# A change to a kernel

A Trainium2 kernel in raw Bass. Each change is traced through the code before it is run; then its result is given, and at the end why.

## The inputs

From the reference program:

~~~python
kernel_name = 'mk_macaron_d2_jaxref_r8_ffe9b1'
~~~

The reference program's inputs, by name, type and shape:

~~~text
L0_attn_x: float32 [4, 1024, 128]
L0_attn_W_in: float32 [128, 1056]
L0_attn_A_log: float32 [32]
L0_attn_dt_bias: float32 [32]
L0_attn_B_norm_bias: float32 [1, 64]
L0_attn_C_norm_bias: float32 [1, 64]
L0_attn_W_out: float32 [256, 128]
L0_ffn_Wg: float32 [128, 8]
L0_ffn_bg: float32 [8]
L0_ffn_W1: float32 [8, 128, 512]
L0_ffn_b1: float32 [8, 512]
L0_ffn_W2: float32 [8, 512, 128]
L0_ffn_b2: float32 [8, 128]
L1_attn_Wq: float32 [128, 128]
L1_attn_bq: float32 [128]
L1_attn_Wk: float32 [128, 128]
L1_attn_bk: float32 [128]
L1_attn_Wv: float32 [128, 128]
L1_attn_bv: float32 [128]
L1_attn_Wo: float32 [128, 128]
L1_attn_bo: float32 [128]
L1_ffn_base_w: float32 [128, 128]
L1_ffn_base_b: float32 [128]
L1_ffn_gate_w: float32 [10, 128]
L1_ffn_lora_A: float32 [8, 16, 128]
L1_ffn_lora_B: float32 [8, 128, 16]
~~~

## The kernel

This version passes the check below. Parts that the changes do not touch are left out, as marked.

~~~python
from contextlib import ExitStack
import numpy as np
import concourse.bass as bass
from concourse import mybir
ALU = mybir.AluOpType
ACT = mybir.ActivationFunctionType
F32 = mybir.dt.float32
F16 = mybir.dt.float16
I32 = mybir.dt.int32
AX_X = mybir.AxisListType.X
P = 128
D = 128
BATCHES, TIME = 4, 1024
TILES = BATCHES * TIME // P
BATCH_TILES = TIME // P
GROUP = 4
GROUPS = TILES // GROUP
# ... lines 18 to 21 left out
    def link(self, ins):
        ins.then_inc(self.sem, 1)
        self.n += 1
        self.eng.wait_ge(self.sem, self.base + self.n)
# ... lines 26 to 30 left out
class Core:
    def __init__(self, nc, ctx, x_in, consts):
# ... lines 33 to 37 left out
        self.rstd = ctx.enter_context(nc.sbuf_tensor("ln_rstd", [P, TILES], F32))
        self.tmp1 = ctx.enter_context(nc.sbuf_tensor("ln_tmp1", [P, TILES], F32))
        self.tmp2 = ctx.enter_context(nc.sbuf_tensor("ln_tmp2", [P, TILES], F32))
        self.minus_half = ctx.enter_context(nc.sbuf_tensor("minus_half", [P, 256], F32))
# ... lines 42 to 58 left out
    def sem(self, name):
        return self.ctx.enter_context(self.nc.semaphore(name))
# ... lines 61 to 80 left out
    def ln_stats(self, dve, chain, var_ready, rstd_ready):
# ... lines 82 to 97 left out
        rstd = self.rstd[:]
# ... lines 99 to 114 left out
    shape = [P, TILES, E]
# ... lines 116 to 130 left out
class ExpertRows:
    def __init__(self, core):
        nc, E, H = core.nc, Experts.E, Experts.H
# ... lines 134 to 139 left out
class Experts:
    E, H, HC = 8, 512, 4
    Y_SCALE = 4096.0
    TOP = 16384.0
    def __init__(self, core, ctx, a, consts, shared, layer):
        nc = core.nc
        self.consts, self.layer = consts, layer
        def sb(name, shape, dt=F32):
            return ctx.enter_context(nc.sbuf_tensor(f"experts{self.layer}_{name}", shape, dt))
        self.Wg, self.bg = a["L0_ffn_Wg"], a["L0_ffn_bg"]
        self.W1, self.b1, self.W2, self.b2 = a["L0_ffn_W1"], a["L0_ffn_b1"], a["L0_ffn_W2"], a["L0_ffn_b2"]
# ... lines 151 to 153 left out
        self.b2_all = sb("b2", [P, self.E, D])
# ... lines 155 to 174 left out
    def part(self, n):
# ... lines 176 to 189 left out
        self.core, nc = core, core.nc
# ... lines 191 to 225 left out
class Preparation:
    def __init__(self, core, ctx, w):
        self.core, self.w = core, w
        nc = self.nc = core.nc
        def sb(name, shape, dt=F32):
            return ctx.enter_context(nc.sbuf_tensor(f"prep_{name}", shape, dt))
# ... lines 232 to 246 left out
        self.scaled, self.high_ready, self.low_ready = sem("scaled"), sem("high_ready"), sem("low_ready")
# ... lines 248 to 255 left out
    def pool_ones(self, pool):
        g_ = self.nc.gpsimd
# ... lines 258 to 260 left out
    def pool_lows(self, pool):
        g_, w = self.nc.gpsimd, self.w
# ... lines 263 to 319 left out
def moe_ffn(core, tag, w, combine, after=None):
    core.next_stage()
    nc = core.nc
    v, s, t, g_ = nc.vector, nc.scalar, nc.tensor, nc.gpsimd
    E, HC = w.E, w.HC
# ... lines 325 to 330 left out
    with ExitStack() as ctx:
        def sb(name, shape, dt=F32):
            return ctx.enter_context(nc.sbuf_tensor(f"{tag}_{name}", shape, dt))
# ... lines 334 to 338 left out
        with ExitStack() as rctx:
            def rsb(name, shape, dt=F32):
                return rctx.enter_context(nc.sbuf_tensor(f"{tag}_{name}", shape, dt))
# ... lines 342 to 357 left out
            at = rsb("at", [P, 2, TILES])
# ... lines 359 to 371 left out
            dve_chain, var_ready, rstd_ready = sem("dve_chain"), sem("var_ready"), sem("rstd_ready")
            y_ready, y_turned, yT_ready, scored, logits_ready = (sem("y_ready"), sem("y_turned"), sem("yT_ready"),
# ... lines 374 to 380 left out
            with nc.Block() as block:
# ... lines 382 to 392 left out
                def _(sp):
# ... lines 394 to 401 left out
                    for q in range(4):
                        part = slice(q * TILES // 4, (q + 1) * TILES // 4)
# ... lines 404 to 410 left out
                def _(dve):
# ... lines 412 to 424 left out
                    def low_rows(g):
                        tiles = slice(g * GROUP, (g + 1) * GROUP)
# ... lines 427 to 429 left out
                    def take_logits(g):
                        tiles = slice(g * GROUP, (g + 1) * GROUP)
# ... lines 432 to 517 left out
                def _(pe):
                    def turn(g):
                        pe.wait_ge(y_ready, g + 1)
# ... lines 521 to 552 left out
                def _(act):
# ... lines 554 to 556 left out
                    s.activation(core.warm[:], core.minus_half[:, 0:1], ACT.Exp).then_inc(core.passed, 1)
                    if prep:
                        prep.act_bias(act)
                    for g in range(GROUPS):
                        act.wait_ge(y_ready, g + 1)
# ... lines 562 to 567 left out
                    s.activation(gap[:, 1], gap[:, 0], ACT.Exp).then_inc(exp_ready, 1)
                    if prep:
                        prep.act_scale(act)
        SC = w.scales
        with ExitStack() as ectx:
            def esb(name, shape, dt=F32):
                return ectx.enter_context(nc.sbuf_tensor(f"{tag}_{name}", shape, dt))
# ... lines 575 to 581 left out
            ps_o = ectx.enter_context(nc.psum_tensor(f"{tag}_ps_o", [P, 2, 512], F32))
# ... lines 583 to 591 left out
            with nc.Block() as block:
# ... lines 593 to 657 left out
                def _(act):
                    s.copy(ident16[:], core.ident[:]).then_inc(ident_ready, 1)
                    s.activation(core.warm[:], core.minus_half[:, 0:1], ACT.Gelu).then_inc(core.passed, 1)
# ... lines 661 to 666 left out
                    def gelu(i):
                        e = owners[i]
                        for c in range(HC):
# ... lines 670 to 673 left out
                            s.activation(hT[:, i % 2, c, :], ps_h[:, i % 2, c, :], ACT.Gelu,
                                         bias=w.b1T[:, bass.ds(e * HC + c, 1)], scale=SC[:, 6:7]).then_inc(h_ready, 1)
# ... lines 676 to 684 left out
                def _(dve):
                    owners = load_owners(dve)
                    def halves(i):
                        if i >= 2:
                            dve.wait_ge(out_done, i - 1)
                        for n in range(2):
                            part = slice(n * HC // 2, (n + 1) * HC // 2)
# ... lines 692 to 695 left out
                            v.scalar_tensor_tensor(h16[:, i % 2, 1, part], hT[:, i % 2, part], SC[:, 5:6],
                                                   h16[:, i % 2, 0, part], ALU.mult, ALU.subtract).then_inc(low_ready, 1)
# ... lines 698 to 722 left out
def interleave(streams):
    waiting = []
    def put(order, start, stream):
        at = next(stream, None)
        if at is not None:
            waiting.append((start + at, order, start, stream))
# ... lines 729 to 734 left out
class Uses:
    GAP = 0.1
    def __init__(self, banks, full, free, streams):
        self.banks, self.full, self.free, self.place, self.taken = banks, full, free, {}, 0
        self.streams = streams = {name: (start + 1e-4 * n, steps) for n, (name, (start, steps)) in enumerate(streams.items())}
        self.moves, self.move = {name: [] for name in streams}, {}
        read, at, moved = [0.0] * len(banks), {name: 0 for name in streams}, {name: 0.0 for name in streams}
# ... lines 742 to 757 left out
    def at(self, name, step):
        return self.streams[name][0] + step + max([0.0] + [move for write, move in self.moves[name] if write <= step])
    def moving(self, name, stream):
        for step in stream:
            yield self.at(name, step) if not isinstance(step, tuple) else self.streams[name][0] + step[0] + self.move[step[1]]
# ... lines 763 to 769 left out
    def written(self, ins, key):
        ins.then_inc(self.full[self.place[key] % len(self.banks)], 1)
    def wait(self, eng, key):
        n, b = divmod(self.place[key], len(self.banks))
        eng.wait_ge(self.full[b], n + 1)
        return self.banks[b]
    def read(self, ins, key):
        ins.then_inc(self.free[self.place[key] % len(self.banks)], 1)
# ... lines 778 to 789 left out
RMS_EPS = 1e-6
# ... lines 791 to 813 left out
def ssm(core, tag, a, consts, combine):
    core.next_stage()
    nc = core.nc
    NT, H, N, R, PD = BATCH_TILES, 32, 64, 2, 8
    DI = H * PD
    XR = DI * R
    K_X, K_V, SLOTS, RAW = 7, 5, 12, 288
    SCALE = float((N * R) ** -0.5)
    W_in, W_out = a["L0_attn_W_in"], a["L0_attn_W_out"]
    DP = W_in.shape[1]
    v, s_, t_, g_ = nc.vector, nc.scalar, nc.tensor, nc.gpsimd
    with ExitStack() as ctx:
        def sb(name, shape, dt=F32):
            return ctx.enter_context(nc.sbuf_tensor(f"{tag}_{name}", shape, dt))
# ... lines 828 to 831 left out
        sums = sb("sums", [P, 8, P])
        shift = sb("shift", [P, 2, P])
        masks = sb("masks", [P, 4, BLOCK])
        A_b = sb("A_b", [P, H])
        bias_b = sb("bias_b", [P, H])
        norm_b = sb("norm_b", [P, 3, N])
        y = sb("y", [P, GROUP, D])
        yT = sb("yT", [P, NT * P])
# ... lines 840 to 848 stand in the diff
        outp = sb("outp", [P, SLOTS, 8, H])
        xw = sb("xw", [P, SLOTS, K_X, H])
        X = sb("X", [P, 2, K_X, XR])
        near = sb("near", [P, 2, 4, R, BLOCK])
        far = sb("far", [P, 2, R, P - BLOCK])
        Y6 = sb("Y6", [P, 6, DI])
        ysum = sb("ysum", [P, DI])
        u = sb("u_out", [P, 2, DI])
        usq = sb("usq", [P, DI])
        uT = sb("uT", [P, 2, 2, P])
        uss = sb("uss", [P, 2])
        ums = sb("ums", [P, 2])
        urs = sb("urs", [P, 2])
        bct = sb("bct", [P, 2, 2, P])
        state = sb("state", [P, 2, DI])
        bank = ctx.enter_context(nc.psum_tensor(f"{tag}_ps", [P, 4, 512], F32))
# ... lines 865 to 872 stand in the diff
        def slots(g):
            return slice(g % 3 * GROUP, g % 3 * GROUP + GROUP)
        def before(g):
            return (g - 3) * GROUP + GROUP
        PERIOD, NORM = 12, 28
        FIRST = 99.5
        K = [FIRST + PERIOD * n for n in range(TILES)]
        C_AT = [K[b * NT] - (58 if b else 50) for b in range(BATCHES)]
        G_AT = [C_AT[g // 2] - (46 if g % 2 else 68 if g else 49.5) for g in range(GROUPS)]
# ... lines 882 to 895 left out
        uses = Uses([ring[:, i, :] for i in range(4)], [sem(f"full{i}") for i in range(4)], [sem(f"free{i}") for i in range(4)], streams)
        def moving(name, stream):
            return 0, uses.moving(name, stream)
        def tile_columns(j):
            return slice(j * P, (j + 1) * P)
        def wait_inputs(eng, n):
# ... lines 902 to 904 left out
            eng.wait_ge(S["w_ready"], g + 1)
        with nc.Block() as block:
            @block.sync
            def _(sp):
                for dst, src in ((win[:], W_in), (wout[:], W_out.rearrange("(i p) d -> p i d", p=P)),
# ... lines 910 to 915 left out
                    sp.dma_start(dst, src).then_inc(S["loaded"], 16)
            @block.tensor
            def _(pe):
                def project(g):
                    yield NORM + 6
                    pe.wait_ge(S["y_ready"], g + 1)
                    ps = uses.take(pe, ("g", g, "y"))
                    for j in range(GROUP):
                        ins = t_.transpose(ps[:, tile_columns(j)], y[:, j, :], core.ident[:])
                    uses.written(ins, ("g", g, "y"))
                    for j in range(GROUP):
                        yield NORM + 10 + 1.5 * j
                        uses.wait_read(pe, ("g", g, "y"))
                        pe.wait_ge(S["loaded"], LOADS)
                        ps = uses.take(pe, ("g", g, j))
                        uses.written(t_.matmul(ps[:, 0:RAW], yT[:, tile_columns(g % 2 * GROUP + j)], win[:, DI + XR:DP],
                                               start=True, stop=True), ("g", g, j))
# ... lines 933 to 941 left out
                def coefficients(b):
                    for n in range(4):
                        yield 13 + 1.3 * n
                        pe.wait_ge(S["coef_in"], b + 1)
# ... lines 946 to 953 left out
                    thm = flat(sm["thm"][:])
# ... lines 955 to 962 left out
                    vn = flat(sm["vn"][:])
# ... lines 964 to 966 left out
                def turn(n):
                    yield -18
                    pe.wait_ge(S["rot_ready"], n // GROUP + 1)
# ... lines 970 to 976 left out
                def dots(n):
                    yield -14
                    uses.wait_read(pe, ("t", n))
                    if n:
                        pe.wait_ge(S["near_ready"], n)
                        pe.wait_ge(S["far_ready"], n)
                    for r in range(R):
                        if r:
                            yield -13
                            pe.wait_ge(S["s_done"], 2 * n + 1)
# ... lines 987 to 993 left out
                        ins.then_inc(S["s_done"], 1)
# ... lines 995 to 1004 left out
                def near_level(n, o, k, x, r, start, stop):
                    for m in range(0, P, BLOCK):
                        rows = slice(m, m + BLOCK)
                        ins = t_.matmul(o[rows], near[rows, n % 2, k, r, :], weighed(n, x, r, rows), start=start, stop=stop,
                                        skip_group_check=True)
                    return ins
                def levels(n):
                    yield 0
                    pe.wait_ge(S["near_ready"], n + 1)
                    pe.wait_ge(S["far_ready"], n + 1)
# ... lines 1015 to 1021 stand in the diff
                            near_level(n, ps_o[0][:, 0:DI], k, k, r, k == 0 and r == 0, k == 1 and r == 1)
                    for r in range(R):
                        ins = near_level(n, ps_o[0][:, DI:], 2, 2, r, r == 0, r == 1)
# ... lines 1025 to 1031 stand in the diff
                            t_.matmul(ps_o[2][m + 32:m + 64, 0:DI], far[m:m + 32, n % 2, r, 0:32],
                                      weighed(n, 5, r, slice(m, m + 32)), start=(r == 0), stop=(r == 1), skip_group_check=True)
                    for r in range(R):
                        ins = t_.matmul(ps_o[1][64:128, DI:], far[0:64, n % 2, r, 32:96], weighed(n, 4, r, slice(0, 64)),
                                        start=(r == 0), stop=(r == 1), skip_group_check=True)
                    ins.then_inc(S["o_done"], 1)
                    pe.wait_ge(S["state_ready"], n + 1)
                    t_.matmul(ps_o[2][:, DI:], flat(bct[:, n % 2, 1:2, :]), state[:, n % 2, :], start=True, stop=True,
                              skip_group_check=True).then_inc(S["o_done"], 1)
# ... lines 1041 to 1060 left out
            def _(act):
                def project(g):
                    b, h = g // 2, g % 2
                    tiles = slice(h * GROUP, (h + 1) * GROUP)
                    yield NORM + 4
                    act.wait_ge(S["rstd"], 2 * g + 2)
                    if g:
                        uses.wait(act, ("g", g - 1, "y"))
                    for j in range(GROUP):
                        n = slice(g * GROUP + j, g * GROUP + j + 1)
                        ins = s_.activation(y[:, j, :], core.x[:, g * GROUP + j, :], ACT.Identity, bias=core.tmp1[:, n], scale=core.rstd[:, n])
                    ins.then_inc(S["y_ready"], 1)
                    yield NORM + 8, ("g", g, "y")
                    ps = uses.wait(act, ("g", g, "y"))
                    if g >= 2:
                        uses.wait(act, ("x", g - 2, 5))
                    uses.read(s_.copy(yT[:, h * GROUP * P:(h + 1) * GROUP * P], ps), ("g", g, "y"))
                    for j in range(GROUP):
                        yield NORM + 12 + 1.5 * j, ("g", g, j)
                        ps = uses.wait(act, ("g", g, j))
# ... lines 1081 to 1092 stand in the diff
                        yield 1.3 * n + 2, ("x", g, k)
                        ps = uses.wait(act, ("x", g, k))
                        if g >= 3:
                            act.wait_ge(S["u_ready"], before(g))
                        if k < 4:
                            ins = s_.activation(zx[:, base + k, 0:512], ps, ACT.Silu)
                        else:
                            two = slice(base + 2 * (k - 4), base + 2 * (k - 4) + 2)
                            ins = s_.activation(zx[:, two, 512:768], ps.rearrange("p (t c) -> p t c", t=2), ACT.Silu)
                        uses.read(ins, ("x", g, k))
                def coefficients(b):
                    yield 1.6
                    act.wait_ge(S["dt_in_ready"], b + 1)
                    s_.activation(sm["e"][:], sm["u"][:], ACT.Exp).then_inc(S["dt_exp"], 1)
                    if b == 0:
                        act.wait_ge(S["loaded"], LOADS)
                        s_.activation(A_b[:], A_b[:], ACT.Exp).then_inc(S["A_ready"], 1)
                    act.wait_ge(S["lam_in_ready"], b + 1)
                    s_.activation(sm["el"][:], sm["lam"][:], ACT.Exp, scale=-1.0).then_inc(S["lam_exp"], 1)
# ... lines 1112 to 1129 stand in the diff
                            for j in range(3):
                                bc = raw[:, t, j * N:(j + 1) * N]
                                ins = s_.mul(bc, bc, rs[:, t * 3 + j:t * 3 + j + 1])
                        ins.then_inc(S["bc_scaled"], 1)
                    yield 24.4
                    act.wait_ge(S["r_ready"], b + 1)
                    s_.activation(sm["sin"][:], sm["ang"][:], ACT.Sin).then_inc(S["sin_ready"], 1)
                    s_.activation(sm["cos"][:], sm["ang"][:], ACT.Sin, scale=0.5).then_inc(S["sin_ready"], 1)
                    act.wait_ge(S["sin_ready"], 4 * b + 2)
                    s_.activation(sm["cos"][:], sm["cos"][:], ACT.Square).then_inc(S["sin_ready"], 1)
                    act.wait_ge(S["sin_ready"], 4 * b + 3)
                    s_.activation(sm["cos"][:], sm["cos"][:], ACT.Copy, bias=1.0, scale=-2.0).then_inc(S["sin_ready"], 1)
                def copy_turned(n):
                    yield -16, ("t", n)
                    ps = uses.wait(act, ("t", n))
                    if n >= 2:
                        act.wait_ge(S["o_done"], 3 * (n - 1))
                    uses.read(s_.copy(bct[:, n % 2].rearrange("p j t -> p (j t)"), ps[:, 0:2 * P]), ("t", n))
                def far_levels(n):
                    yield -10.8
                    act.wait_ge(S["near_ready"], n + 1)
                    if n >= 2:
                        act.wait_ge(S["o_done"], 3 * (n - 1))
                    s_.copy(far[0:96, n % 2], ps_s[0:96, n % 2, :, BLOCK:]).then_inc(S["far_ready"], 1)
                def square(n):
# ... lines 1155 to 1160 left out
                    s_.activation(usq[:], u[:, n % 2, :], ACT.Square, accum_out=uss[:, n % 2:n % 2 + 1]).then_inc(S["uss_ready"], 1)
# ... lines 1162 to 1172 left out
            def _(pool):
# ... lines 1174 to 1178 left out
                def norm(g):
# ... lines 1180 to 1184 left out
                    g_.tensor_tensor(half, even, odd, ALU.subtract).then_inc(chain.sem, 1)
                    g_.tensor_tensor(mean, even, odd, ALU.add).then_inc(chain.sem, 1)
                    chain.n += 2
                    chain.link(g_.tensor_tensor(var, core.stats[:, ts, 2], core.stats[:, ts, 5], ALU.add))
                    chain.link(g_.tensor_tensor(half, half, half, ALU.mult))
                    g_.tensor_scalar(mean, mean, -0.5, None, ALU.mult).then_inc(chain.sem, 1)
                    g_.tensor_scalar(half, half, 0.25, None, ALU.mult).then_inc(chain.sem, 1)
                    chain.n += 2
                    chain.link(g_.tensor_scalar(var, var, 1.0 / D, LN_EPS, ALU.mult, ALU.add))
                    chain.link(g_.tensor_tensor(var, var, half, ALU.add))
                    g_.tensor_tensor(core.rstd[:, ts], var, core.minus_half[:, 0:GROUP], ALU.pow).then_inc(S["rstd"], 1)
                    pool.wait_ge(S["rstd"], 2 * g + 1)
# ... lines 1197 to 1204 stand in the diff
                    if n >= 2:
                        pool.wait_ge(S["o_done"], 3 * (n - 1))
                    q, shape = n % SLOTS, [P, K_X - K_V, H, 16]
                    g_.tensor_tensor(X[:, n % 2, K_V:].rearrange("p k (h d) -> p k h d", h=H),
                                     zx[:, q, 256:768].rearrange("p (h d) -> p h d", h=H).unsqueeze(1).broadcast_to(shape),
                                     xw[:, q, K_V:].unsqueeze(3).broadcast_to(shape), ALU.mult).then_inc(S["x2_ready"], 1)
                def sum_up(n):
                    yield 9.8
# ... lines 1213 to 1216 left out
                    g_.tensor_tensor(u[:, n % 2, :], ysum[:], zx[:, n % SLOTS, 0:256], ALU.mult).then_inc(S["u_ready"], 1)
                def inverse_rms(n):
# ... lines 1219 to 1221 left out
                    g_.tensor_scalar(ums[:, m], uss[:, m], 1.0 / DI, RMS_EPS, ALU.mult, ALU.add).then_inc(S["ums_ready"], 1)
# ... lines 1223 to 1225 left out
                    g_.tensor_tensor(urs[:, m], ums[:, m], core.minus_half[:, 0:1], ALU.pow).then_inc(S["urs_ready"], 1)
                interleave([(K[n], weigh(n)) for n in range(TILES)] + [(K[n], sum_up(n)) for n in range(TILES)] +
                           [(K[n], inverse_rms(n)) for n in range(TILES)] + [(G_AT[g], fetch(g)) for g in range(GROUPS)] +
                           [(G_AT[g], norm(g)) for g in range(GROUPS)] + [(C_AT[b], coefficients(b)) for b in range(BATCHES)])
                core.clear(pool)
            @block.vector
            def _(dve):
                chain = Chain(dve, S["dve_chain"])
                T3 = [P, NT, H]
                c = {n: x[:] for n, x in sm.items()}
                bc3 = raw[:, :, 0:3 * N].rearrange("p t (j n) -> p t j n", j=3)
                def take(g):
# ... lines 1238 to 1249 stand in the diff
                        for j in range(GROUP):
                            uses.wait_read(dve, ("g", g, j))
                    dve.wait_ge(S["loaded"], LOADS)
# ... lines 1253 to 1261 stand in the diff
                        chain.link(v.tensor_scalar(A_b[:], A_b[:], -1.0, None, ALU.mult))
# ... lines 1263 to 1282 stand in the diff
                        dve.wait_ge(S["bc_scaled"], 2 * b + h + 1)
                        chain.link(v.tensor_tensor(raw[:, tiles, 0:3 * N], raw[:, tiles, 0:3 * N], norm_b[:].rearrange("p j n -> p (j n)")
                                                   .unsqueeze(1).broadcast_to([P, GROUP, 3 * N]), ALU.mult))
                    yield 20.9, ("c", b, "ang")
                    ps = uses.wait(dve, ("c", b, "ang"))
                    chain.link(v.tensor_scalar(flat(c["turn"]), ps[:, 0:256], 1.0 / TWO_PI, ROUND_MAGIC, ALU.mult, ALU.add))
                    chain.link(v.tensor_scalar(c["turn"], c["turn"], ROUND_MAGIC, None, ALU.subtract))
                    yield 22.5, ("c", b, "ang")
# ... lines 1291 to 1294 left out
                    v.tensor_scalar(c["ang"], c["ang"], PI_F32, -PI_F32, ALU.min, ALU.max).then_inc(S["r_ready"], 1)
                    for h in range(2):
                        g = 2 * b + h
                        tiles = slice(h * GROUP, (h + 1) * GROUP)
                        yield 25 + 3 * h, ("c", b, "vn")
                        ps = uses.wait(dve, ("c", b, "vn"))
                        vn = ps[:, h * P:(h + 1) * P].rearrange("p (t h) -> p t h", t=GROUP)
                        dve.wait_ge(S["leafx_ready"], g + 1)
                        uses.wait_read(dve, ("c", b, h))
                        uses.wait_read(dve, ("c", b, 2 + h))
                        if g >= 3:
                            dve.wait_ge(S["x_ready"], before(g))
                            dve.wait_ge(S["x2_ready"], before(g))
# ... lines 1308 to 1311 left out
                        ins = v.tensor_tensor(c["w"][:, tiles], c["g"][:, tiles], vn, ALU.add)
                        if h:
                            uses.read(ins, ("c", b, "vn"))
                            uses.wait_read(dve, ("c", b, "vn"))
                        else:
                            chain.link(ins)
                        chain.link(v.tensor_tensor(w[:, :, 2:6, :], outp[:, slots(g), 1:5, :], c["w"][:, tiles].unsqueeze(2)
                                                   .broadcast_to([P, GROUP, 4, H]), ALU.mult))
# ... lines 1320 to 1347 stand in the diff
                    if n >= 2:
                        dve.wait_ge(S["o_done"], 3 * (n - 1))
                    shape = [P, 4, R, BLOCK]
                    v.tensor_tensor(near[:, n % 2], ps_s[:, n % 2, :, 0:BLOCK].unsqueeze(1).broadcast_to(shape),
                                    masks[:].unsqueeze(2).broadcast_to(shape), ALU.mult).then_inc(S["near_ready"], 1)
                def weigh(n):
                    yield -15.5
                    wait_inputs(dve, n)
                    if n >= 2:
                        dve.wait_ge(S["o_done"], 3 * (n - 1))
# ... lines 1358 to 1361 left out
                def states(n):
                    i, now, then = n % NT, state[:, n % 2, :], state[:, (n + 1) % 2, :]
                    if i == 0:
                        yield -3
                        if n >= 2:
                            dve.wait_ge(S["o_done"], 3 * (n - 1))
# ... lines 1368 to 1370 left out
                    if i:
                        yield 0.5
                        dve.wait_ge(S["o_done"], 3 * n)
# ... lines 1374 to 1376 left out
                    yield 2.6, ("st", n)
                    ps = uses.wait(dve, ("st", n))
                    if i:
                        uses.read(v.tensor_tensor(then, then, ps[:, 0:DI], ALU.add), ("st", n))
                    else:
                        if n:
                            dve.wait_ge(S["o_done"], 3 * n)
                        uses.read(v.tensor_copy(then, ps[:, 0:DI]), ("st", n))
# ... lines 1385 to 1403 stand in the diff
                    v.tensor_tensor(ysum[:], Y6[:, 0], Y6[:, 1], ALU.add).then_inc(S["summed_up"], 1)
                def finish(n):
                    yield 23.5, ("r", n)
                    ps = uses.wait(dve, ("r", n))
                    dve.wait_ge(S["urs_ready"], n + 1)
                    xt = core.x[:, n, :]
                    uses.read(v.scalar_tensor_tensor(xt, ps[:, 0:D], urs[:, n % 2:n % 2 + 1], xt, ALU.mult, ALU.add), ("r", n))
# ... lines 1411 to 1413 left out
                for i in range(3):
                    v.memset(ps_o[i], 0.0).then_inc(S["dve_chain"], 1)
                v.memset(bank[:, 3, :], 0.0).then_inc(S["dve_chain"], 1)
                chain.n += 4
                dve.wait_ge(chain.sem, chain.n)
                dve.sem_inc(S["zeroed"], 1)
                interleave([(K[n], scale(n)) for n in range(TILES)] +
# ... lines 1421 to 1427 stand in the diff
    def __init__(self):
        H = TIME // 2
        low = [[(0, 0, H, 0)], [(1, P, H - P, 0), (3, 3 * P, P, H - P)], [(2, 2 * P, 2 * P, 0)]]
        high = [[(kb, H, H, 0)] for kb in range(4)] + [[(kb + 4, q0 + H, width, at) for kb, q0, width, at in piece] for piece in low]
        self.pieces = (low, high)
        self.works, self.flushes, self.last_work, self.steps = [], {}, {}, GROUPS * 4
        for s in range(self.steps):
# ... lines 1435 to 1471 left out
class LastWeights:
    LOADS = 16 * 15
    def __init__(self, core, ctx, a, consts):
        nc, self.a, self.consts = core.nc, a, consts
        def sb(name, shape):
            return ctx.enter_context(nc.sbuf_tensor(f"last_{name}", shape, F32))
# ... lines 1478 to 1484 left out
        self.bias = sb("bias", [P, 4 * D])
        self.order = sb("order", [P, self.E])
        self.tri = sb("tri", [P, P])
        self.loaded = core.sem("last_loaded")
# ... lines 1489 to 1491 left out
    def load(self, sp):
        a, rows = self.a, self.rows
        for n, x in enumerate("qkvo"):
            sp.dma_start(rows[:, n, :], a[f"L1_attn_W{x}"]).then_inc(self.loaded, 16)
            sp.dma_start(self.bias[:, n * D:(n + 1) * D], a[f"L1_attn_b{x}"].unsqueeze(0).broadcast_to([P, D])).then_inc(self.loaded, 16)
        for dst, src in ((rows[:, 4, :], a["L1_ffn_base_w"]), (rows[:, 5, :], a["L1_ffn_lora_A"].rearrange("e r d -> (e r) d")),
# ... lines 1498 to 1501 left out
            sp.dma_start(dst, src).then_inc(self.loaded, 16)
def layer1(core, tag, a, out, weights, combine):
    core.next_stage()
    nc = core.nc
    NH, DK, HG, SPLIT = 16, 8, 4, 4
    SCALE = float(1.0 / np.sqrt(DK * 2.0) / 1.5)
    UNIT = 64.0
    VW, VP = DK + 1, 32
    H = TIME // 2
    ET, RANK, _ = a["L1_ffn_lora_A"].shape
    E = a["L1_ffn_gate_w"].shape[0]
    PSLOTS = 14
    v, s_, t_, g_ = nc.vector, nc.scalar, nc.tensor, nc.gpsimd
    cut = Scores()
    NW = len(cut.works)
    with ExitStack() as ctx:
        def sb(name, shape, dt=F32):
            return ctx.enter_context(nc.sbuf_tensor(f"{tag}_{name}", shape, dt))
# ... lines 1520 to 1522 left out
        wcat, lB, wqkv, wo, base_b, bias, order, tri = (weights.wcat, weights.lB, weights.wqkv, weights.wo, weights.base_b,
# ... lines 1524 to 1533 left out
        ss, rn, rt = (sb(n, [P, GROUP * 2 * NH]) for n in ("ss", "rn", "rt"))
# ... lines 1535 to 1543 left out
        bank = ctx.enter_context(nc.psum_tensor(f"{tag}_ps", [P, 5, 512], F32))
        bank2 = ctx.enter_context(nc.psum_tensor(f"{tag}_ps2", [P, 3, 512], F32))
        ps_s = [bank[:, 0:2, :], bank[:, 2:4, :]]
        ps_o = bank[:, 4, :]
# ... lines 1548 to 1550 left out
        S = {n: sem(n) for n in names}
# ... lines 1552 to 1570 left out
        uses = Uses([bank2[:, i, :] for i in range(3)], [sem(f"full{i}") for i in range(3)], [sem(f"free{i}") for i in range(3)], streams)
        with nc.Block() as block:
            @block.tensor
            def _(pe):
# ... lines 1575 to 1618 left out
                def scores():
                    for w, (s, visits) in enumerate(cut.works):
# ... lines 1621 to 1633 left out
                        ins.then_inc(S["s_done"], 1)
# ... lines 1635 to 1661 left out
                def project(g):
                    yield 1
                    pe.wait_ge(S["o_done"], 4 * g + 4)
                    turn(("e", g, "o"), O[:, g % 2])
                    yield 5
                    uses.wait_read(pe, ("e", g, "o"))
                    multiply(("e", g, "out"), oT, wo[:], D)
                def turn_weights():
                    pe.wait_ge(weights.loaded, weights.LOADS)
# ... lines 1671 to 1685 left out
            def _(act):
                def lora(i, g):
# ... lines 1688 to 1704 left out
                    s_.activation(flat(left[i][:]), flat(left[i][:]), ACT.Exp).then_inc(S[f"exp{i}"], 1)
                def heads(g):
# ... lines 1707 to 1713 left out
                    if g:
                        act.wait_ge(S["ss_ready"], g)
                    s_.activation(sq[:], qk[:, g % 2], ACT.Square).then_inc(S["squared"], 1)
                    yield 19
                    act.wait_ge(S["ss_ready"], g + 1)
                    if g:
                        act.wait_ge(S["qn_ready"], g)
                    s_.activation(rn[:], ss[:], ACT.Ln).then_inc(S["act_chain"], 1)
                    act.wait_ge(S["act_chain"], g + 1)
                    s_.activation(rn[:], rn[:], ACT.Exp, scale=-0.5).then_inc(S["norm_ready"], 1)
                    for j in range(GROUP):
                        yield 33.8 + 1.2 * j, ("p", g, j)
                        b, at = g // 2, (g % 2 * GROUP + j) * P
# ... lines 1727 to 1729 left out
                def exps():
                    for w, (s, visits) in enumerate(cut.works):
                        yield BEGIN + w
                        act.wait_ge(S["s_done"], w + 1)
                        if w >= PSLOTS:
                            before, read = cut.works[w - PSLOTS]
                            act.wait_ge(S["pv_done"], cut.flushes[before, read[-1][0]])
                        for i, n, width in cut.runs[w]:
                            s_.activation(probs[:, w % PSLOTS, i:i + n, 0:width], ps_s[w % 2][:, i:i + n, 0:width], ACT.Exp,
                                          scale=SCALE / (UNIT * UNIT)).then_inc(S["e_done"], 1)
                def project(g):
                    yield 3, ("e", g, "o")
                    ps = uses.wait(act, ("e", g, "o"))
                    if g:
                        uses.wait(act, ("e", g - 1, "out"))
                    uses.read(s_.copy(oT[:], ps), ("e", g, "o"))
# ... lines 1746 to 1758 left out
            def _(pool):
                chain = Chain(pool, S["pool_chain"])
                def norm(i, g):
# ... lines 1762 to 1769 left out
                    g_.tensor_tensor(half, even, odd, ALU.subtract).then_inc(chain.sem, 1)
                    g_.tensor_tensor(mean, even, odd, ALU.add).then_inc(chain.sem, 1)
# ... lines 1772 to 1774 left out
                    g_.tensor_scalar(mean, mean, 0.5, None, ALU.mult).then_inc(chain.sem, 1)
                    g_.tensor_scalar(half, half, 0.25, None, ALU.mult).then_inc(chain.sem, 1)
# ... lines 1777 to 1779 left out
                    g_.tensor_tensor(core.rstd[:, ts], var, core.minus_half[:, 0:GROUP], ALU.pow).then_inc(S[f"rstd{i}"], 1)
                def heads(g):
# ... lines 1782 to 1786 left out
                    for n in range(2):
                        qn = qk[:, g % 2].rearrange("p j (n h d) -> p j n h d", n=2, d=DK)[:, :, n]
                        for m in range(2):
                            g_.tensor_copy(split[:, :, n, :, m if n == 0 else 2 * m, :], qn).then_inc(S["hi_ready"], 1)
# ... lines 1791 to 1812 left out
            def _(dve):
# ... lines 1814 to 1917 left out
                    v.tensor_scalar(ss[:], ss[:], 1e-16, None, ALU.max).then_inc(S["ss_ready"], 1)
# ... lines 1919 to 1964 left out
                        dve.sem_inc(S["o_done"], 1)
                def project(g):
                    xg = core.x[:, group(g), :]
                    yield 6.8, ("e", g, "out")
                    ps = uses.wait(dve, ("e", g, "out"))
                    uses.read(v.scalar_tensor_tensor(xg, ps.rearrange("p (j d) -> p j d", j=GROUP), 0.5, xg, ALU.mult, ALU.add), ("e", g, "out"))
                    uses.wait_read(dve, ("e", g, "out"))
                    chain.link(v.tensor_tensor(xg, xg, bias[:, 3 * D:4 * D].unsqueeze(1).broadcast_to([P, GROUP, D]), ALU.add))
                    count(2, g)
# ... lines 1974 to 1993 left out
        core = Core(nc, ctx, a["L0_attn_x"], consts)
# ... lines 1995 to 2033 left out
~~~

## The check

Each version is built for the chip and then run in the instruction-level simulator with its race detector on. The run must end, and the outputs must be finite and agree with the reference within bounds. A version can fail by a data race, a semaphore race, a deadlock, NaN or inf, wrong values, a read of memory that it has not written, or a refusal by the build. The simulator fills memory that was never written with NaN and refuses most reads of bytes that still belong to an earlier tile.

## Change 1, to the kernel above

~~~diff
--- before.py
+++ after.py
@@ -840,9 +840,10 @@
         zx = sb("zx", [P, SLOTS, DI + XR])
         raw = sb("raw", [P, NT, RAW])
         rot = sb("rot", [P, SLOTS, 3, N])
-        scratch = sb("scratch", [P, GROUP * 3 * N])
+        part = [sb(f"part{i}", [P, GROUP, 3, N]) for i in range(2)]
         sm = {n: sb(n, [P, NT, H]) for n in ("u", "e", "dt", "lam", "g", "vn", "w", "ld", "ldf", "thm", "ang",
                                              "turn", "sin", "cos", "leafx", "el")}
+        squares = sb("squares", [P, 2, 3, N])
         dtm = sb("dtm", [P, NT])
         ss = sb("ss", [P, NT * 3])
         rs = sb("rs", [P, NT * 3])
@@ -865,8 +866,8 @@
         ring = ctx.enter_context(nc.psum_tensor(f"{tag}_ring", [P, 4, 512], F32))
         ps_o = [bank[:, i, :] for i in range(3)]
         ps_s = bank[:, 3, :].rearrange("p (s r l) -> p s r l", s=2, r=R)
-        names = ("loaded dve_chain pool_chain rstd y_ready A_ready zeroed squared summed dt_in_ready dt_exp lam_in_ready lam_exp "
-                 "ln_done ss_ready rs_ready bc_scaled coef_in leafx_ready r_ready sin_ready w_ready rot_ready s_done near_ready far_ready "
+        names = ("loaded dve_chain pool_chain rstd y_ready A_ready zeroed summed0 summed1 dt_in_ready dt_exp lam_in_ready lam_exp el_done "
+                 "ln_done lam_done rs_ready bc_scaled coef_in leafx_ready r_ready sin_ready w_ready rot_ready s_done near_ready far_ready "
                  "x_ready x2_ready o_done scaled halved summed_up state_ready u_ready uss_ready ums_ready urs_ready added").split()
         S = {n: sem(n) for n in names}
         LOADS = 160
@@ -1015,7 +1016,7 @@
                     pe.wait_ge(S["x_ready"], n + 1)
                     pe.wait_ge(S["x2_ready"], n + 1)
                     if n:
-                        pe.wait_ge(S["scaled"], 3 * n - 2)
+                        pe.wait_ge(S["scaled"], 2 * n - 1)
                     pe.wait_ge(S["zeroed"], 1)
                     for k in range(2):
                         for r in range(R):
@@ -1025,7 +1026,7 @@
                     ins.then_inc(S["o_done"], 1)
                     yield 3
                     if n:
-                        pe.wait_ge(S["scaled"], 3 * n)
+                        pe.wait_ge(S["scaled"], 2 * n)
                     for r in range(R):
                         near_level(n, ps_o[1][:, 0:DI], 3, 3, r, r == 0, r == 1)
                         for m in (0, 64):
@@ -1081,12 +1082,18 @@
                         if b:
                             act.wait_ge(S["rot_ready"], 2 * b)
                         uses.read(s_.copy(raw[:, h * GROUP + j, :], ps[:, 0:RAW]), ("g", g, j))
-                    yield NORM + 19
                     for j in range(GROUP):
+                        yield NORM + 18 + 1.2 * j
                         uses.wait_read(act, ("g", g, j))
-                    if g:
-                        act.wait_ge(S["summed"], g)
-                    s_.activation(scratch[:].rearrange("p (t c) -> p t c", t=GROUP), raw[:, tiles, 0:3 * N], ACT.Square).then_inc(S["squared"], 1)
+                        if b:
+                            act.wait_ge(S["rs_ready"], 2 * b)
+                        if b or j:
+                            act.wait_ge(S[f"summed{h}"], 4 * b + j)
+                        for n in range(3):
+                            at = (h * GROUP + j) * 3 + n
+                            ins = s_.activation(squares[:, h, n, :], raw[:, h * GROUP + j, n * N:(n + 1) * N], ACT.Square,
+                                                accum_out=ss[:, at:at + 1])
+                        ins.then_inc(S[f"summed{h}"], 1)
                 def widen(g):
                     base = slots(g).start
                     for n, k in enumerate((0, 1, 4, 2, 3, 5)):
@@ -1112,18 +1119,22 @@
                     yield 2.4
                     act.wait_ge(S["dt_exp"], b + 1)
                     s_.activation(sm["u"][:], sm["e"][:], ACT.Ln, bias=1.0).then_inc(S["ln_done"], 1)
+                    act.wait_ge(S["lam_exp"], b + 1)
+                    s_.activation(sm["el"][:], sm["el"][:], ACT.Ln, bias=1.0).then_inc(S["el_done"], 1)
+                    act.wait_ge(S["el_done"], b + 1)
+                    s_.activation(sm["lam"][:], sm["el"][:], ACT.Exp, scale=-1.0).then_inc(S["lam_done"], 1)
                     for n in range(4):
                         yield 16.5 + 1.3 * n, ("c", b, n)
                         g, k0 = 2 * b + n % 2, n // 2 * 4
                         ps = uses.wait(act, ("c", b, n))
                         if g >= 3:
-                            act.wait_ge(S["scaled"], 3 * before(g))
+                            act.wait_ge(S["scaled"], 2 * before(g))
                         if k0 == 0:
                             s_.activation(flat(sm["leafx"][:, n * GROUP:(n + 1) * GROUP]), ps[:, 0:P], ACT.Exp,
                                           scale=-1.0).then_inc(S["leafx_ready"], 1)
                         uses.read(s_.activation(outp[:, slots(g), k0:k0 + 4].rearrange("p t k h -> p k t h"),
                                                 ps.rearrange("p (k t h) -> p k t h", k=4, t=GROUP), ACT.Exp), ("c", b, n))
-                    act.wait_ge(S["rs_ready"], b + 1)
+                    act.wait_ge(S["rs_ready"], 2 * b + 2)
                     for h in range(2):
                         yield 20.8 + 1.6 * h
                         for t in range(h * GROUP, (h + 1) * GROUP):
@@ -1197,8 +1208,13 @@
                     g_.tensor_tensor(half, mean, core.rstd[:, ts], ALU.mult).then_inc(S["rstd"], 1)
                 def coefficients(b):
                     yield 7
-                    pool.wait_ge(S["ss_ready"], b + 1)
-                    g_.tensor_tensor(rs[:], ss[:], core.minus_half[:, 0:NT * 3], ALU.pow).then_inc(S["rs_ready"], 1)
+                    for h in range(2):
+                        pool.wait_ge(S[f"summed{h}"], 4 * (b + 1))
+                    if b:
+                        pool.wait_ge(S["bc_scaled"], 2 * b)
+                    g_.tensor_scalar(rs[:], ss[:], 1.0 / N, RMS_EPS, ALU.mult, ALU.add).then_inc(S["rs_ready"], 1)
+                    pool.wait_ge(S["rs_ready"], 2 * b + 1)
+                    g_.tensor_tensor(rs[:], rs[:], core.minus_half[:, 0:NT * 3], ALU.pow).then_inc(S["rs_ready"], 1)
                 def weigh(n):
                     yield -13
                     wait_inputs(pool, n)
@@ -1238,12 +1254,6 @@
                     for j in range(GROUP):
                         yield 2.6 * j + 6.9 * g + 8 if g < 2 else 5 * j + 11
                         combine.add(dve, g * GROUP + j)
-                def project(g):
-                    h = g % 2
-                    yield NORM + 22.5
-                    dve.wait_ge(S["squared"], g + 1)
-                    v.tensor_reduce(ss[:, h * 12:h * 12 + 12], scratch[:].rearrange("p (t n) -> p t n", n=N), AX_X,
-                                    ALU.add).then_inc(S["summed"], 1)
                 def coefficients(b):
                     yield 0.5
                     for g in (2 * b, 2 * b + 1):
@@ -1253,9 +1263,6 @@
                     chain.link(v.tensor_tensor(c["u"], raw[:, :, 192:224], bias_b[:].unsqueeze(1).broadcast_to(T3), ALU.add))
                     v.tensor_scalar(c["u"], c["u"], 30.0, None, ALU.min).then_inc(S["dt_in_ready"], 1)
                     v.tensor_scalar(c["lam"], raw[:, :, 224:256], -80.0, None, ALU.max).then_inc(S["lam_in_ready"], 1)
-                    yield 6.2
-                    dve.wait_ge(S["summed"], 2 * b + 2)
-                    v.tensor_scalar(ss[:], ss[:], 1.0 / N, RMS_EPS, ALU.mult, ALU.add).then_inc(S["ss_ready"], 1)
                     yield 6.6
                     if b == 0:
                         dve.wait_ge(S["A_ready"], 1)
@@ -1263,20 +1270,16 @@
                         chain.link(v.tensor_scalar(norm_b[:, 2, :], norm_b[:, 2, :], SCALE, None, ALU.mult))
                     dve.wait_ge(S["ln_done"], b + 1)
                     chain.link(v.tensor_scalar(c["dt"], c["u"], 0.5, 0.0001, ALU.min, ALU.max))
-                    dve.wait_ge(S["lam_exp"], b + 1)
-                    chain.link(v.tensor_scalar(c["el"], c["el"], 1.0, None, ALU.add))
-                    chain.link(v.reciprocal(c["lam"], c["el"]))
                     chain.link(v.tensor_tensor(c["ld"], c["dt"], A_b[:].unsqueeze(1).broadcast_to(T3), ALU.mult))
                     yield 8
                     chain.link(v.tensor_scalar(c["ldf"], c["ld"], LEAF_FLOOR, None, ALU.max))
+                    chain.link(v.tensor_reduce(dtm[:], c["dt"], AX_X, ALU.add))
+                    chain.link(v.scalar_tensor_tensor(c["thm"], raw[:, :, 256:288], 1.0 / H, dtm[:].unsqueeze(2).broadcast_to(T3),
+                                                      ALU.mult, ALU.mult))
+                    yield 9.5
+                    dve.wait_ge(S["lam_done"], b + 1)
                     chain.link(v.tensor_tensor(c["g"], c["lam"], c["dt"], ALU.mult))
-                    chain.link(v.tensor_scalar(c["lam"], c["lam"], -1.0, 1.0, ALU.mult, ALU.add))
-                    chain.link(v.tensor_tensor(c["vn"], c["lam"], c["dt"], ALU.mult))
-                    yield 9.5
-                    chain.link(v.tensor_reduce(dtm[:], c["dt"], AX_X, ALU.add))
-                    chain.link(v.tensor_scalar(dtm[:], dtm[:], 1.0 / H, None, ALU.mult))
-                    v.tensor_tensor(c["thm"], raw[:, :, 256:288], dtm[:].unsqueeze(2).broadcast_to(T3),
-                                    ALU.mult).then_inc(S["coef_in"], 1)
+                    v.tensor_tensor(c["vn"], c["dt"], c["g"], ALU.subtract).then_inc(S["coef_in"], 1)
                     for h in range(2):
                         tiles = slice(h * GROUP, (h + 1) * GROUP)
                         yield 26.6 + 2.4 * h
@@ -1320,28 +1323,27 @@
                         v.tensor_tensor(w[:, :, 6, :], outp[:, slots(g), 6, :], c["w"][:, tiles], ALU.mult).then_inc(S["w_ready"], 1)
                     yield 29.5
                     dve.wait_ge(S["sin_ready"], 4 * b + 4)
-                    part = [scratch[:, i * 384:(i + 1) * 384].rearrange("p (t j n) -> p t j n", t=GROUP, j=3) for i in range(2)]
                     for h in range(2):
                         g = 2 * b + h
-                        tiles, shape = slice(h * GROUP, (h + 1) * GROUP), [P, GROUP, 3, N // 2]
-                        cosb = c["cos"][:, tiles].unsqueeze(2).broadcast_to(shape)
-                        sinb = c["sin"][:, tiles].unsqueeze(2).broadcast_to(shape)
-                        b1, b2 = bc3[:, tiles, :, 0:N // 2], bc3[:, tiles, :, N // 2:N]
-                        for i, (p, q, op) in enumerate(((b1, b2, ALU.add), (b2, b1, ALU.subtract))):
-                            yield 30.5 + 3.4 * h + 1.7 * i
-                            chain.link(v.tensor_tensor(part[0], p, cosb, ALU.mult))
-                            chain.link(v.tensor_tensor(part[1], q, sinb, ALU.mult))
-                            if g >= 3 and i == 0:
-                                last = before(g) - 1
-                                uses.wait(dve, ("t", last))
-                                if last % NT < NT - 1:
-                                    uses.wait(dve, ("st", last))
-                            ins = v.tensor_tensor(rot[:, slots(g), :, i * (N // 2):(i + 1) * (N // 2)], part[0], part[1], op)
+                        tiles = slice(h * GROUP, (h + 1) * GROUP)
+                        pairs, shape = raw[:, tiles, 0:3 * N].rearrange("p t (k n) -> p t k n", n=N // 2), [P, GROUP, 6, N // 2]
+                        yield 30.5 + 3.4 * h
+                        for i, name in enumerate(("cos", "sin")):
+                            chain.link(v.tensor_tensor(part[i][:].rearrange("p t j (k n) -> p t (j k) n", k=2), pairs,
+                                                       c[name][:, tiles].unsqueeze(2).broadcast_to(shape), ALU.mult))
                             if i == 0:
-                                chain.link(ins)
-                            else:
-                                ins.then_inc(S["rot_ready"], 1)
-                                dve.wait_ge(S["rot_ready"], g + 1)
+                                yield 31.5 + 3.4 * h
+                        if g >= 3:
+                            last = before(g) - 1
+                            uses.wait(dve, ("t", last))
+                            if last % NT < NT - 1:
+                                uses.wait(dve, ("st", last))
+                        one, two = slice(0, N // 2), slice(N // 2, N)
+                        yield 32.5 + 3.4 * h
+                        chain.link(v.tensor_tensor(rot[:, slots(g), :, one], part[0][:, :, :, one], part[1][:, :, :, two], ALU.add))
+                        v.tensor_tensor(rot[:, slots(g), :, two], part[0][:, :, :, two], part[1][:, :, :, one],
+                                        ALU.subtract).then_inc(S["rot_ready"], 1)
+                        dve.wait_ge(S["rot_ready"], g + 1)
                 def near_levels(n):
                     yield -12
                     dve.wait_ge(S["s_done"], 2 * n + 2)
@@ -1385,19 +1387,20 @@
                     uses.wait_read(dve, ("st", n))
                     dve.sem_inc(S["state_ready"], 1)
                 def scale(n):
-                    for i in range(3):
-                        yield (4.3, 6.2, 7.2)[i]
-                        dve.wait_ge(S["o_done"], 3 * n + i + 1)
+                    for i, banks in enumerate((slice(0, 1), slice(1, 3))):
+                        yield (4.3, 7)[i]
+                        dve.wait_ge(S["o_done"], 3 * n + (1, 3)[i])
                         if n:
                             dve.wait_ge(S["summed_up"], n)
-                        v.tensor_tensor(Y6[:, 2 * i:2 * i + 2].rearrange("p k (h d) -> p (k h) d", h=H),
-                                        ps_o[i].rearrange("p (q d) -> p q d", d=PD),
-                                        outp[:, n % SLOTS, 2 * i:2 * i + 2, :].rearrange("p k h -> p (k h)").unsqueeze(2)
-                                        .broadcast_to([P, 2 * H, PD]), ALU.mult).then_inc(S["scaled"], 1)
-                        if i:
-                            dve.wait_ge(S["scaled"], 3 * n + i + 1)
-                            dve.wait_ge(S["halved"], 2 * n + i - 1)
-                            v.tensor_tensor(Y6[:, 0:2], Y6[:, 0:2], Y6[:, 2 * i:2 * i + 2], ALU.add).then_inc(S["halved"], 1)
+                        k = slice(2 * banks.start, 2 * banks.stop)
+                        v.tensor_tensor(Y6[:, k].rearrange("p k (h d) -> p (k h) d", h=H),
+                                        bank[:, banks, :].rearrange("p b (q d) -> p (b q) d", d=PD),
+                                        outp[:, n % SLOTS, k, :].rearrange("p k h -> p (k h)").unsqueeze(2)
+                                        .broadcast_to([P, (k.stop - k.start) * H, PD]), ALU.mult).then_inc(S["scaled"], 1)
+                    for i in (1, 2):
+                        dve.wait_ge(S["scaled"], 2 * n + 2)
+                        dve.wait_ge(S["halved"], 2 * n + i - 1)
+                        v.tensor_tensor(Y6[:, 0:2], Y6[:, 0:2], Y6[:, 2 * i:2 * i + 2], ALU.add).then_inc(S["halved"], 1)
                     dve.wait_ge(S["halved"], 2 * n + 2)
                     if n:
                         dve.wait_ge(S["u_ready"], n)
@@ -1421,7 +1424,6 @@
                            [moving(("st", n), states(n)) if n % NT < NT - 1 else (K[n], states(n)) for n in range(TILES)] +
                            [(K[n], near_levels(n)) for n in range(TILES)] + [(K[n], weigh(n)) for n in range(TILES)] +
                            [moving(("r", n), finish(n)) for n in range(TILES)] + [(G_AT[g], take(g)) for g in range(GROUPS)] +
-                           [moving(("g", g), project(g)) for g in range(GROUPS)] +
                            [moving(("c", b), coefficients(b)) for b in range(BATCHES)])
 class Scores:
     CAPS = (2, 2)
~~~

### Trace

**Step 1. Inventory.**
- Buffers: `scratch` (768 fp32) goes. `part[0..1]` [P,4,3,64] and `squares` [P,2,3,64] arrive.
- Names: `squared`, `summed`, `ss_ready` go. `summed0`, `summed1`, `el_done`, `lam_done` arrive.
- PE `levels`: the `scaled` waits become 2n-1 and 2n.
- ACT `project`: four steps of three Square activations with `accum_out` into `ss`.
- ACT `coefficients`: Ln on `el`, Exp into `lam`; `scaled` becomes 2*before(g); `rs_ready` becomes 2b+2.
- Pool `coefficients`: `rs` is made by two instructions.
- DVE: `project` and the `ss` step go; `lam`, `thm`, `g`, `vn` are reworked; the rotation uses whole products; `scale` reads bank 0, then banks 1 and 2 together.

**Step 2. Space and names.** `part` takes 2*3072 = 6144 B and `squares` 1536 B, against 3072 B freed, so growth is 4608 B per partition. The printed ssm buffers sum to roughly 160 KB and `core.x` adds 16 KB, but buffers of `Core` and `combine` are left out, so no total can be formed. One more semaphore is used on balance. All removed names lose their printed users in the diff.

**Step 3. Can the Square steps overwrite `squares` too early?** For g=0, j=0 there is no wait. j=1 waits `summed0` >= 1, j=2 >= 2, j=3 >= 3. For g=2 (b=1) j=0 waits 4, the exact total of g=0. For g=7 (b=3, h=1) j=3 waits `summed1` >= 15. Each h has its own slice and semaphore, so interleaving g=0 and g=1 cannot mix them. The increment sits on the third activation only; the Trainium skill describes ScalarE's queue as strict FIFO, and the three outputs are disjoint. `at` runs 0..23, filling `ss` [P,24].

**Step 4. `ss` and `rs` across batches.** ACT writes `ss` of b=1 only after `rs_ready` >= 2. Pool's read of `ss` for b=0 increments to 1, so it is done. Pool waits 4(b+1) on both sums, then `bc_scaled` >= 2b before it overwrites `rs`; that closes the old reads by `s_.mul`. The pow waits `rs_ready` >= 2b+1, so its in-place input is complete. ACT scales `raw` only after 2b+2, hence after all squares were read.

**Step 5. Could this form a cycle?** C_AT[0]=49.5, C_AT[1]=137.5. Squares of g=1 sit at 49.5 to 53.1, Pool's step at 56.5. Squares of g=2 sit at 69.5+46 = 115.5 and need Pool's step at 56.5. In batch b Pool needs `bc_scaled` 2b from the previous batch, 88 or 96 units earlier. No backward edge appears; ring moves come from lines left out.

**Step 6. Sigmoid by Ln and Exp.** Exp writes `el`=e^-x; ACT waits `lam_exp` >= b+1, then Ln in place, waits `el_done`, then writes `lam` = exp(-ln(1+e^-x)) = sigmoid(x). Input is clipped at -80, so e^80 is near 5.5e34, finite in fp32. May the next batch's Exp overwrite `el` while the last Exp reads it? It waits `lam_in_ready`, which DVE issues after its own `lam_done` wait. DVE's later write of `lam` is ordered the same way.

**Step 7. `thm`, `g`, `vn`.** `thm` = raw*(1/H)*sum(dt), the old value in another order; the operands are [P,8,32], with `dtm` broadcast. It is chained before `coef_in`. `g` = lam*dt is chained, and `vn` = dt-g equals (1-lam)*dt. PE's wait on `coef_in` covers both. `lam` no longer holds 1-lam; lines 1308 to 1311 are left out, and no printed line reads it later.

**Step 8. Rotation.** `pairs` is [P,4,6,32] with tile stride 288; the cosine view is [P,4,32] broadcast over 6. The first half is b1*cos + b2*sin, the second b2*cos - b1*sin, as before. Both products are linked before use. The next h overwrites `part[0]` only after `dve.wait_ge(S["rot_ready"], g + 1)`, which covers the subtract, and the add was linked. For g=3, before(3)=4, last=3: the waits on ("t",3) and ("st",3) stand before the first write to `rot`. ACT's next `raw` copies wait `rot_ready` 2b, after the products.

**Step 9. Timing of `rot_ready` for g=0.** It is issued at 49.5+32.5 = 82.0, while PE's `turn(0)` is at 81.5. Does DVE need that stalled PE first? Its next dependent step, near_levels(0), is at 87.5, after 82.0. The old position, 81.7, was also later than 81.5. PE merely stalls.

**Step 10. `scale`.** n=0: bank 0 after `o_done` >= 1, banks 1 and 2 after 3. The third increment is on the state matmul, the last writer of bank 2, issued after the bank 1 writers. Shapes: k=0:2 gives 64x8, k=2:6 gives 128x8 for output, PSUM and `outp` alike. The Trainium skill says trn2 allows reading several PSUM banks with one instruction, and only one input is in PSUM.

PE for n=1 waits 1 before bank 0 and 2 before banks 1 and 2; for n=31, 61 and 62. While DVE reads banks 1 and 2, PE may write bank 0 only. The adds wait `scaled` 2n+2 and `halved` 2n, then 2n+1. `Y6` reuse waits `summed_up` n, and the `halved` 2n+2 wait closes the adds' reads. For `outp` reuse at g=3, 2*4 = 8 is exactly tiles 0 to 3.

**Step 11. Can the `o_done` 3n+3 wait at 7 lock?** The state matmul needs `state_ready` n+1, issued by states(n-1) at K[n-1]+2.6 or, at a batch start, around -3. Both precede scale(n) in DVE order.

**Step 12. Weighing.** No printed line yields a fault. The riskiest access is the joint read of banks 1 and 2, closed by `o_done` 3n+3 on one side and `scaled` 2n on the other. Remaining doubts are the 4608 B of growth and the lines left out. The forecast is a pass.

Verdict before the run: it passes the check (chance of passing: 82 in 100).

### Result

The version passed the check.

## Why change 1 passed

A near version deadlocked:

~~~text
DeadlockException: Deadlock detected!
simulate(): machine quiescent with 47 timeline(s) still parked — deadlock:
  core 0 I-11543: parked on SemWait { wait: SyncWait { sync_type: semaphore, id: 182, ant_name: Some("ssm_summed"), wait_mode: sem_ge_imm, wait_value: Some(4), wait_reg: None }, receive_overhead_ns: 8 }
  core 0 I-12672: parked on SemWait { wait: SyncWait { sync_type: semaphore, id: 182, ant_name: Some("ssm_summed"), wait_mode: sem_ge_imm, wait_value: Some(8), wait_reg: None }, receive_overhead_ns: 35 }
[cut]
~~~

From that version to this one:

~~~diff
--- before.py
+++ after.py
@@ -844,5 +844,5 @@
         sm = {n: sb(n, [P, NT, H]) for n in ("u", "e", "dt", "lam", "g", "vn", "w", "ld", "ldf", "thm", "ang",
                                              "turn", "sin", "cos", "leafx", "el")}
-        squares = sb("squares", [P, 3, N])
+        squares = sb("squares", [P, 2, 3, N])
         dtm = sb("dtm", [P, NT])
         ss = sb("ss", [P, NT * 3])
@@ -867,5 +867,5 @@
         ps_o = [bank[:, i, :] for i in range(3)]
         ps_s = bank[:, 3, :].rearrange("p (s r l) -> p s r l", s=2, r=R)
-        names = ("loaded dve_chain pool_chain rstd y_ready A_ready zeroed summed dt_in_ready dt_exp lam_in_ready lam_exp el_done "
+        names = ("loaded dve_chain pool_chain rstd y_ready A_ready zeroed summed0 summed1 dt_in_ready dt_exp lam_in_ready lam_exp el_done "
                  "ln_done lam_done rs_ready bc_scaled coef_in leafx_ready r_ready sin_ready w_ready rot_ready s_done near_ready far_ready "
                  "x_ready x2_ready o_done scaled halved summed_up state_ready u_ready uss_ready ums_ready urs_ready added").split()
@@ -1088,11 +1088,11 @@
                         if b:
                             act.wait_ge(S["rs_ready"], 2 * b)
-                        if g or j:
-                            act.wait_ge(S["summed"], 4 * g + j)
+                        if b or j:
+                            act.wait_ge(S[f"summed{h}"], 4 * b + j)
                         for n in range(3):
                             at = (h * GROUP + j) * 3 + n
-                            ins = s_.activation(squares[:, n, :], raw[:, h * GROUP + j, n * N:(n + 1) * N], ACT.Square,
+                            ins = s_.activation(squares[:, h, n, :], raw[:, h * GROUP + j, n * N:(n + 1) * N], ACT.Square,
                                                 accum_out=ss[:, at:at + 1])
-                        ins.then_inc(S["summed"], 1)
+                        ins.then_inc(S[f"summed{h}"], 1)
                 def widen(g):
                     base = slots(g).start
@@ -1209,5 +1209,6 @@
                 def coefficients(b):
                     yield 7
-                    pool.wait_ge(S["summed"], 8 * (b + 1))
+                    for h in range(2):
+                        pool.wait_ge(S[f"summed{h}"], 4 * (b + 1))
                     if b:
                         pool.wait_ge(S["bc_scaled"], 2 * b)
~~~

The riskiest point is the count that orders the Square steps, because ACT interleaves two groups. With `C_AT[0]` = 49.5, `G_AT[0]` is 0 and `G_AT[1]` is 3.5. The steps `NORM + 18 + 1.2 * j` then put group 0 at 46, 47.2, 48.4 and 49.6, and group 1 at 49.5 to 53.1. On these printed positions, group 1's first step comes before group 0's last.

The near version counted both groups on one semaphore. Group 1, j=0 waited `4 * g + j` = 4 with only 3 increments issued. The fourth would come from group 0, j=3, queued behind that wait on ACT. The message shows a park on `ssm_summed` at 4, and another at 8, which is Pool's `8 * (b + 1)` for b=0. The message names no engines, so that pairing is likely, though the values match.

The passing version waits `act.wait_ge(S[f"summed{h}"], 4 * b + j)`. Group 1, j=0 then has no `summed` wait, and group 0, j=3 waits 3 on its own count. `squares[:, h, n, :]` gives each group its own bytes, so no order between the groups is needed. Pool waits `4 * (b + 1)` on both semaphores before it reads `ss`. The rule is from the code: a wait must not need an increment queued later on the same engine.

The trace in hindsight. The forecast was right. Step 3 decided it: "Each h has its own slice and semaphore, so interleaving g=0 and g=1 cannot mix them." It did not work out that group 1 at 49.5 overtakes group 0 at 49.6; step 5 printed only the first of these.

Step 10 is false in "PE may write bank 0 only": `project` also writes the ring through `uses.take` with no printed wait on `scaled`. Its "bank 0 only" holds just among the three `ps_o` banks.

Steps 5 and 9 rest on moves in left-out lines, step 7 on left-out readers of `lam`, and step 11 on left-out state lines. The pass settles that the 4608 B of growth fits and that no lock arises in the simulator; chip behaviour is not run.

To carry over. When one semaphore counts steps of streams interleaved on one engine, sort the scheduled positions across neighbouring groups and check that no wait needs an increment issued later on that queue. A count and a buffer slice per overlapping stream remove the need for an order between them.
